# A change to a kernel

A Trainium2 kernel in raw Bass. Each change is traced through the code before it is run; then its result is given, and at the end why.

## The inputs

From the reference program:

~~~python
kernel_name = 'mk_lm_tower_d1_tok_ids512_r4_5c5a82'
~~~

The reference program's inputs, by name, type and shape:

~~~text
x: int32 [16, 512]
L0_tok_W: float32 [128, 50257]
L0_attn_W1: float32 [128, 10]
L0_attn_W2: float32 [10, 128]
L0_ffn_router_w1: float32 [128, 128]
L0_ffn_router_b1: float32 [128]
L0_ffn_router_w2: float32 [8, 128]
L0_ffn_router_b2: float32 [8]
L0_ffn_norm_s_w: float32 [128]
L0_ffn_norm_s_b: float32 [128]
L0_ffn_norm_t_w: float32 [128]
L0_ffn_norm_t_b: float32 [128]
L0_ffn_sp_in_w: float32 [4, 384, 128]
L0_ffn_sp_in_b: float32 [4, 384]
L0_ffn_sp_out_w: float32 [4, 128, 128]
L0_ffn_sp_out_b: float32 [4, 128]
L0_ffn_tq_w: float32 [4, 128, 128]
L0_ffn_tq_b: float32 [4, 128]
L0_ffn_tk_w: float32 [4, 128, 128]
L0_ffn_tk_b: float32 [4, 128]
L0_ffn_tv_w: float32 [4, 128, 128]
L0_ffn_tv_b: float32 [4, 128]
L0_ffn_tp_w: float32 [4, 128, 128]
L0_ffn_tp_b: float32 [4, 128]
L0_ffn_cross_in_w: float32 [384, 128]
L0_ffn_cross_in_b: float32 [384]
L0_ffn_cross_out_w: float32 [128, 128]
L0_ffn_cross_out_b: float32 [128]
L0_ffn_norm_mlp_w: float32 [128]
L0_ffn_norm_mlp_b: float32 [128]
L0_ffn_mlp_w1: float32 [512, 128]
L0_ffn_mlp_b1: float32 [512]
L0_ffn_mlp_w2: float32 [128, 512]
L0_ffn_mlp_b2: float32 [128]
~~~

## The kernel

This version passes the check below. Parts that the changes do not touch are left out, as marked.

~~~python
from contextlib import ExitStack
import concourse.bass as bass
from concourse import mybir
ALU = mybir.AluOpType
ACT = mybir.ActivationFunctionType
AX_X = mybir.AxisListType.X
F32 = mybir.dt.float32
BF16 = mybir.dt.bfloat16
I32 = mybir.dt.int32
U32 = mybir.dt.uint32
P = 128
B, T = 16, 512
NB = T // P
H, HD = 8, 16
K = 4
F = 4 * P
NPART = 3
Q_PARTS = (0, 0, 0, 1, 1, 2)
K_PARTS = (0, 1, 2, 0, 1, 0)
NPROD = len(Q_PARTS)
# ... lines 21 to 26 stand in the diff
SCALE_D = 512.0 ** -0.5
NEG = -1e30
EXP_AND_LN = 6
# ... lines 30 to 40 left out
TILES = H * NB
# ... lines 42 to 44 left out
W_Q, W_K, W_V, W_BQ, W_BK, W_BV = 0, P, 2 * P, 3 * P, 3 * P + 1, 3 * P + 2
# ... lines 46 to 53 left out
def exists(b):
    return not isinstance(b, int) or 0 <= b < B
# ... lines 56 to 62 left out
def desk_use(name, b):
    if name[0] in "qkv" and name[1] == "S" and isinstance(b, int) and b == 0:
# ... lines 65 to 68 left out
    if isinstance(i, int):
        return desk_count(i) + sum(exists(i + DESK_BATCH[u]) for u in order[:at])
    return DESK_FIRST + DESK_USES * (i - STEADY[0]) + at
def unit_no(kind, b):
    if kind == "C":
        return 3 * B - 1 if isinstance(b, int) and b == B - 1 else 3 * b + 4
    if isinstance(b, int) and b == 0:
        return "ST".index(kind)
    return 3 * b - 1 + "ST".index(kind)
def ring_place(kind, b, n, ring):
    steady = {"S": -1, "T": 0, "C": 4}
    u = unit_no(kind, b) if isinstance(b, int) else steady[kind] % 3
# ... lines 81 to 84 left out
def at_least(eng, sem, value):
    if not isinstance(value, int) or value > 0:
        eng.wait_ge(sem, value)
def program(nc, x_ids, table, w12, router_w1, router_b1, router_w2, router_b2, norms, s_in, s_out, t_in, t_out,
            c_in, c_out, c_bias, mlp_w1, mlp_b1, mlp_w2, mlp_b2, out):
    out_v = out.rearrange("b (n p) d -> b p n d", p=P)
    with ExitStack() as ctx:
        ident = ctx.enter_context(nc.sbuf_tensor("ident", [P, P], F32))
        low = ctx.enter_context(nc.sbuf_tensor("low", [P, 1], F32))
        high = ctx.enter_context(nc.sbuf_tensor("high", [P, 1], F32))
        eps_t = ctx.enter_context(nc.sbuf_tensor("eps_t", [P, NB], F32))
        minus_half = ctx.enter_context(nc.sbuf_tensor("minus_half", [P, NB], F32))
        norm_cols = ctx.enter_context(nc.sbuf_tensor("norm_cols", [P, 6], F32))
        expert = ctx.enter_context(nc.sbuf_tensor("expert", [1, 2 * B], I32))
        X = ctx.enter_context(nc.sbuf_tensor("X", [P, B * NB, P + 2], F32))
        xhatT = ctx.enter_context(nc.sbuf_tensor("xhatT", [P, B, T], F32))
        psum = ctx.enter_context(nc.psum_tensor("psum", [P, 8, 512], F32))
        scrap = ctx.enter_context(nc.sbuf_tensor("scrap", [1, 1], F32))
        shared = (scrap, ident, low, high, eps_t, minus_half, norm_cols, expert, X, xhatT, psum)
        embed_and_mix(nc, shared, x_ids, table, w12, router_w1, router_b1, router_w2, router_b2, norms, out_v)
        attend(nc, shared, s_in, s_out, t_in, t_out, c_in, c_out, c_bias)
        feed_forward(nc, shared, mlp_w1, mlp_b1, mlp_w2, mlp_b2, out_v)
def halves_of_pairs(eng, body, peeled, steady, last):
    for pair in range(peeled):
        body(2 * pair, 0)
        body(2 * pair + 1, 1)
    with eng.Fori(peeled, steady) as pair:
        body(2 * pair, 0)
        body(2 * pair + 1, 1)
    for pair in range(steady, last):
        body(2 * pair, 0)
        body(2 * pair + 1, 1)
def pair_of(b, odd):
    return b // 2 if isinstance(b, int) else (b - odd) // 2
def settle(nc, scrap):
    nc.vector.memset(scrap[:], 0.0)
def tokens(tile, b, n):
    return tile[:, bass.ds(NB * b + n, 1), 0:P].rearrange("p o d -> p (o d)")
def embed_and_mix(nc, shared, x_ids, table, w12, router_w1, router_b1, router_w2, router_b2, norms, out_v):
    scrap, ident, low, high, eps_t, minus_half, norm_cols, expert, X, xhatT, psum = shared
    with ExitStack() as ctx:
        def sb(name, shape, dt=F32):
            return ctx.enter_context(nc.sbuf_tensor(name, shape, dt))
# ... lines 128 to 134 stand in the diff
        rb2 = sb("rb2", [B, 2 * K])
        place = sb("place", [B, K])
        mean_col = sb("mean_col", [P, 1])
        h = sb("h", [P, B * NB, P])
# ... lines 139 to 145 stand in the diff
        rstd3_t = sb("rstd3_1", [P, NB])
        shift3 = sb("shift3", [P, NB])
        vare2 = sb("vare2", [P, NB])
        vare3 = sb("vare3_t", [P, NB])
# ... lines 150 to 156 stand in the diff
        ng = sb("ng", [B * NB // 2, 2, P])
        ng_r = sb("ng_r", [B * NB // 2, 2, P])
        ng_p = sb("ng_p", [B * NB // 2, 2, NPART, P], BF16)
# ... lines 160 to 163 left out
        rl = sb("rl", [B, 2 * K])
        rsc = sb("rsc", [B, 8])
        rex = sb("rex", [B, 2 * K])
# ... lines 167 to 185 stand in the diff
        neg_step = sem("neg_step")
        rows_in = [sem("rows_in0"), sem("rows_in1")]
        logits_in = sem("logits_in")
# ... lines 189 to 198 left out
        xh_ready = sem("xh_ready")
        turned2 = sem("turned2")
        xhatT_kept = sem("xhatT_kept")
# ... lines 202 to 237 stand in the diff
                    sp.wait_ge(h2_ready, b + 1)
                    sp.dma_start(out_v[bass.ds(b, 1), :, :, :].rearrange("b p n d -> p (b n) d"),
                                 h[:, bass.ds(NB * b, NB), :]).then_inc(h2_saved, 16)
# ... lines 241 to 245 left out
            def _(pool):
                nc.gpsimd.memset(ident[:], 0.0)
                nc.gpsimd.memset(mean_col[:], 1.0 / T)
                nc.gpsimd.memset(eps_t[:], EPS)
                nc.gpsimd.memset(minus_half[:], -0.5)
                nc.gpsimd.iota(place[:], pattern=[[1, K]], base=-K, channel_multiplier=0,
                               allow_small_or_imprecise_dtypes=True).then_inc(consts, 1)
# ... lines 253 to 259 stand in the diff
                    for n in range(NB):
                        nc.gpsimd.indirect_dma_start(
# ... lines 262 to 276 stand in the diff
                    nc.gpsimd.tensor_tensor(vare[:], mv[:, :, 1], eps_t[:], ALU.add).then_inc(var, 1)
                    pool.wait_ge(var, number + 1)
                    if used:
                        at_least(pool, used, number)
                    nc.gpsimd.tensor_tensor(rstd, vare[:], minus_half[:], ALU.pow).then_inc(done, 1)
# ... lines 282 to 286 left out
                halves_of_pairs(pool, roots, 1, B // 2, B // 2 + 1)
            @block.vector
            def _(dve):
                def statistics(source, b, six_ready, stats, mv):
# ... lines 291 to 295 left out
                    for n in range(NB):
                        last = nc.vector.bn_aggr(mv[:, n, :], six[:, n, :])
                    last.then_inc(stats, 1)
                def normalise(to, source, mv, rstd, done):
                    for n in range(NB):
                        last = nc.vector.tensor_scalar(to(n), source(n), mv[:, n, 0:1], rstd[:, n:n + 1],
# ... lines 302 to 309 stand in the diff
                nc.vector.tensor_scalar(low[:], high[:], -1.0, 1.0, ALU.mult, ALU.add)
                def negate(half):
                    dve.wait_ge(max_turned, half + 1)
                    nc.vector.tensor_scalar(ng[:, half, :], psum[0:B * NB // 2, MAXIMA, 0:P], -1.0, None, ALU.mult)\
                        .then_inc(neg_step, 1)
                    dve.wait_ge(neg_step, 5 * half + 1)
                    nc.vector.tensor_copy(ng_p[:, half, 0, :], ng[:, half, :]).then_inc(neg_step, 1)
                    dve.wait_ge(neg_step, 5 * half + 2)
                    nc.vector.tensor_tensor(ng_r[:, half, :], ng[:, half, :], ng_p[:, half, 0, :], ALU.subtract)\
                        .then_inc(neg_step, 1)
                    dve.wait_ge(neg_step, 5 * half + 3)
                    nc.vector.tensor_copy(ng_p[:, half, 1, :], ng_r[:, half, :]).then_inc(neg_step, 1)
                    dve.wait_ge(neg_step, 5 * half + 4)
# ... lines 323 to 354 stand in the diff
                        dve.wait_ge(summed, b + 1)
                        sums = psum[:, 4:6, :].rearrange("p a (c e) -> p a c e", c=2)
                        nc.vector.reciprocal(rsum[:].rearrange("p (a c) -> p a c", a=2), sums[:, :, :, P])\
                            .then_inc(recip, 1)
                        dve.wait_ge(recip, b + 1)
                        for n in range(NB):
                            last = nc.vector.scalar_tensor_tensor(
                                out=tokens(h, b, n), in0=sums[:, n // 2, n % 2, 0:P], scalar=rsum[:, n:n + 1],
                                in1=tokens(h, b, n), op0=ALU.mult, op1=ALU.add)
# ... lines 364 to 366 left out
                        statistics(lambda n: tokens(h, b, n), b, six2, stats2, mv2[:, odd, :, :])
                    if exists(b - 2):
                        dve.wait_ge(rstd3, b - 1)
                        at_least(dve, xh_ready, b - 2)
                        nc.vector.scalar_tensor_tensor(out=shift3[:], in0=mv3[:, :, 0], scalar=-1.0, in1=rstd3_t[:],
                                                       op0=ALU.mult, op1=ALU.mult).then_inc(shift_ready, 1)
                    if exists(b - 1):
# ... lines 374 to 376 left out
                        at_least(dve, x_stored, b - 2)
                        normalise(lambda n: xs[:, 1 - odd, n, :], lambda n: tokens(h, b - 1, n),
                                  mv2[:, 1 - odd, :, :], rstd2_t[:, 1 - odd, :], x_ready)
# ... lines 380 to 385 stand in the diff
                dve.wait_ge(r_pe, 2)
                nc.vector.tensor_tensor(rl[:], psum[0:B, 1, 0:2 * K], rb2[:], ALU.add).then_inc(r_dve, 1)
# ... lines 388 to 390 left out
                nc.vector.tensor_scalar(rsc[:, 1:2], rsc[:, 0:1], -1.0, None, ALU.mult).then_inc(r_dve, 1)
                dve.wait_ge(r_act, 2)
                nc.vector.reciprocal(rsc[:, 3:4], rsc[:, 2:3]).then_inc(r_dve, 1)
                dve.wait_ge(r_dve, 5)
                nc.vector.tensor_scalar(rl[:], rex[:], rsc[:, 3:4], None, ALU.mult).then_inc(r_dve, 1)
# ... lines 396 to 399 left out
                for a in range(2):
                    last = nc.vector.scalar_tensor_tensor(out=rpen[:, K * a:K * a + K], in0=rl[:, K * a:K * a + K],
                                                          scalar=rsc[:, 4 + a:5 + a], in1=place[:],
                                                          op0=ALU.is_ge, op1=ALU.mult)
# ... lines 404 to 407 left out
                dve.wait_ge(r_dve, 9)
                nc.vector.tensor_scalar(rid_i[:], rid[:], float(K), float(K - 1), ALU.add, ALU.min).then_inc(r_dve, 1)
# ... lines 410 to 435 stand in the diff
                    nc.scalar.activation(probs[:, odd, :, :], psum[:, 0:4, :], ACT.Exp, scale=SCALE_D).then_inc(exped, 1)
                def keep(b, odd):
                    act.wait_ge(x_ready, b + 1)
                    act.wait_ge(summed, b + 1)
                    nc.scalar.activation(X[:, bass.ds(NB * b, NB), 0:P], xs[:, odd, :, :], ACT.Copy).then_inc(x_stored, 1)
                    act.wait_ge(turned2, b + 1)
                    nc.scalar.activation(xhatT[:, bass.ds(b, 1), :].rearrange("p o t -> p (o t)"),
                                         psum[:, TURN, :], ACT.Copy).then_inc(xhatT_kept, 1)
                def again(b, odd):
                    act.wait_ge(shift_ready, b + 1)
                    at_least(act, turned2, b)
                    for n in range(NB):
                        last = nc.scalar.activation(xh[:, n, :], xs[:, odd, n, :], ACT.Identity,
                                                    bias=shift3[:, n:n + 1], scale=rstd3_t[:, n:n + 1])
                    last.then_inc(xh_ready, 1)
                def soften_and_keep(b, odd):
                    if exists(b + 1):
                        soften(b + 1, 1 - odd)
                    if exists(b - 3):
                        keep(b - 3, 1 - odd)
# ... lines 456 to 458 left out
                halves_of_pairs(act, soften_and_keep, 2, B // 2 - 1, B // 2 + 2)
                act.wait_ge(r_pe, 1)
                nc.scalar.activation(rh[:], psum[:, 0, 0:B], ACT.Gelu, bias=rb1[:]).then_inc(r_act, 1)
                act.wait_ge(r_dve, 4)
                nc.scalar.activation(rex[:], rl[:], ACT.Exp, bias=rsc[:, 1:2], accum_out=rsc[:, 2:3]).then_inc(r_act, 1)
            @block.tensor
# ... lines 465 to 512 stand in the diff
                                psum[:, 4 + n // 2, 256 * (n % 2):256 * (n % 2) + P + 1],
                                probs[:, odd, s, P * n:P * n + P],
                                X[:, bass.ds(NB * b + s, 1), 0:P + 1].rearrange("p o d -> p (o d)"),
                                start=(s == 0), stop=(s == NB - 1))
                    last.then_inc(summed, 1)
                def turn(b, odd):
                    pe.wait_ge(x_ready, b + 1)
                    for n in range(NB):
                        last = nc.tensor.matmul(psum[:, POOLED, bass.ds(b, 1)], xs[:, odd, n, :], mean_col[:],
# ... lines 522 to 525 left out
                    for n in range(NB):
                        last = nc.tensor.transpose(psum[:, TURN, P * n:P * n + P], xh[:, n, :], ident[:])
                    last.then_inc(turned2, 1)
                def mix_and_turn(b, odd):
                    if isinstance(b, int) and b == B // 2 - 3:
                        pe.wait_ge(rows_in[1], 16 * NPART)
                    if exists(b + 1):
                        logits(b + 1)
                    if exists(b):
                        mix(b, odd)
# ... lines 536 to 543 stand in the diff
                pe.wait_ge(exped, B)
                nc.tensor.matmul(psum[:, 0, 0:B], rw1[:], pooled[:], start=True, stop=True).then_inc(r_pe, 1)
                pe.wait_ge(r_act, 1)
                nc.tensor.matmul(psum[0:B, 1, 0:2 * K], rh[:], rw2[:], start=True, stop=True).then_inc(r_pe, 1)
def attend(nc, shared, s_in, s_out, t_in, t_out, c_in, c_out, c_bias):
    scrap, ident, low, high, eps_t, minus_half, norm_cols, expert, X, xhatT, psum = shared
    with ExitStack() as ctx:
        def sb(name, shape, dt=F32):
            return ctx.enter_context(nc.sbuf_tensor(name, shape, dt))
        def sem(name):
            return ctx.enter_context(nc.semaphore(name))
        KINDS = "STC"
# ... lines 556 to 564 left out
        mx = {k: sb(f"mx_{k}", [P, TILES]) for k in KINDS}
# ... lines 566 to 571 left out
        rem = [sb(f"rem_{c}", [P, T]) for c in "qk"]
        parts = [sb(f"parts_{c}", [P, NPART, T], BF16) for c in "qk"]
        ng = sb("ng2", [HALF, 2, P])
        ng_r = sb("ng2_r", [HALF, 2, P])
        ng_p = sb("ng2_p", [HALF, 2, NPART, P], BF16)
# ... lines 577 to 601 left out
        scored = sem("scored2")
        reduced = sem("reduced2")
        neg_step = [sem("neg_step0"), sem("neg_step1")]
# ... lines 605 to 607 left out
        cut, cut_seen = sem("cut"), sem("cut_seen")
# ... lines 609 to 620 left out
        def affine_no(i, slot):
            if isinstance(i, int) and i == B:
# ... lines 623 to 649 left out
            return P * (tile // 4 % NB) if kind == "T" else 0
# ... lines 651 to 684 left out
        with nc.Block() as block:
            @block.sync
            def _(sp):
                def weights(kind, b, tile, packs, done, use):
# ... lines 689 to 693 left out
                    sp.dma_start(tile[:], packs[bass.ds(e, 1), :, :].rearrange("o p n -> p (o n)")).then_inc(done, 16)
                def fold(b):
# ... lines 696 to 700 left out
                    sp.dma_start(w_fold[:], folds[:, bass.ds(e, 1), :].rearrange("p o n -> p (o n)")).then_inc(fold_in, 16)
                def stack(kind, b, c):
                    if exists(b):
                        if c == 0 and (not isinstance(b, int) or b >= 1):
                            sp.wait_ge(logits_in, TILES * (unit_no(kind, b - 1) + 1))
                        tile, order = ((qs[kind], Q_PARTS), (ks[kind], K_PARTS))[c]
                        for part, done in enumerate((hi_done, mid_done, lo_done)):
                            sp.wait_ge(done, 2 * unit_no(kind, b) + c + 1)
                            for g in range(NPROD):
                                if order[g] == part:
                                    sp.dma_start(tile[HD * g:HD * g + HD, :, :],
                                                 parts[c][:, part, :]).then_inc(stack_in[kind], 16)
                def rows(kind, b, half):
                    if not exists(b):
                        return
                    sp.wait_ge(neg_step[half], NEG_STEPS * (unit_no(kind, b) + 1))
# ... lines 717 to 742 left out
            def _(pool):
                def affine(to, b, norm, name):
# ... lines 745 to 747 left out
                    nc.gpsimd.tensor_tensor(scaled[:], xhatT[:, bass.ds(b, 1), :].rearrange("p o t -> p (o t)"), w,
                                            ALU.mult).then_inc(scaled_in, 1)
# ... lines 750 to 760 left out
                def split_high(kind, b, c):
                    if exists(b):
                        n = 2 * unit_no(kind, b) + c
                        pool.wait_ge(desk_free, desk_use("qk"[c] + kind, b) + 1)
                        if before(kind, b):
                            pk, pb = before(kind, b)
                            pool.wait_ge(stack_in[pk], 16 * 2 * NPROD * (pb + 1))
                        pool.sem_inc(split_seen, 1)
                        nc.gpsimd.tensor_copy(parts[c][:, 0, :], f32[c][:]).then_inc(hi_done, 1)
# ... lines 770 to 772 left out
                def split_low(kind, b, c):
                    if exists(b):
# ... lines 775 to 777 left out
                        nc.gpsimd.tensor_copy(parts[c][:, 1, :], rem[c][:]).then_inc(mid_done, 1)
# ... lines 779 to 781 left out
                def split_maxima(kind, b, half):
# ... lines 783 to 787 left out
                    if before(kind, b):
                        pk, pb = before(kind, b)
                        pool.wait_ge(rows_in[half][pk], 16 * NPART * (pb + 1))
# ... lines 791 to 863 left out
            def _(dve):
# ... lines 865 to 867 left out
                def reduce(kind, b, n):
                    u = unit_no(kind, b)
                    dve.wait_ge(scored, TILES * u + n + 1)
                    tile = psum[:, ring_place(kind, b, n, RL), :]
                    if kind == "T":
                        dve.sem_inc(scored_seen, 1)
                        last_key = P * (n % NB + 1)
                        nc.vector.tensor_tensor_reduce(tile[:, 0:last_key], tile[:, 0:last_key],
                                                       causal[:, T - last_key:T], 1.0, NEG, ALU.add, ALU.max,
                                                       mx[kind][:, n:n + 1]).then_inc(reduced, 1)
                    else:
                        nc.vector.tensor_reduce(mx[kind][:, n:n + 1], tile, AX_X, ALU.max, negate=True).then_inc(reduced, 1)
# ... lines 880 to 886 left out
                    nc.vector.tensor_scalar(ng[:, half, :], desk[0:HALF, 0:P], -1.0 if kind == "T" else 1.0, None, ALU.mult)\
                        .then_inc(desk_free, 1)
                def values(kind, b):
# ... lines 890 to 894 left out
                    for g in range(GQ):
                        last = nc.vector.tensor_tensor(
# ... lines 897 to 931 left out
                                nc.vector.scalar_tensor_tensor(out=t_outT[:], in0=desk, scalar=w_out["T"][:, O_B:O_B + 1],
                                                               in1=xres[:], op0=ALU.add, op1=ALU.add)\
# ... lines 934 to 951 left out
            def _(act):
                def project(kind, b, c):
# ... lines 954 to 958 left out
                    shift = w_fold[:, P:P + 1] if kind == "C" and c == 0 else w_in[kind][:, W_BQ + c:W_BQ + c + 1]
                    nc.scalar.activation(f32[c][:], desk, ACT.Identity, bias=shift)\
                        .then_inc(desk_free, 1)
                def exponential(kind, b, n):
# ... lines 963 to 967 left out
                    nc.scalar.activation(probs[:, group_place(kind, b, n // 4), n % 4, t0:T], psum[:, LOGITS + ring_place(kind, b, n, RC), t0:T], ACT.Exp,
                                         scale=SCALE).then_inc(exped, 1)
                def second_group(kind, b, step):
# ... lines 971 to 975 left out
                    else:
                        nc.scalar.activation(u_high[:], sums, ACT.Copy, scale=high[:]).then_inc(high_out, 1)
                def first_group(kind, b, step):
# ... lines 979 to 983 left out
                    else:
                        at_least(act, o_ready, u)
                        nc.scalar.activation(u_all[:], sums, ACT.Copy, scale=low[:]).then_inc(low_out, 1)
                def reciprocal(kind, b):
                    u = unit_no(kind, b)
                    act.wait_ge(swapped, u + 1)
                    at_least(act, o_ready, u)
                    nc.scalar.activation(s_recip[:], s_right[:], ACT.Exp, scale=-1.0).then_inc(recip, 1)
# ... lines 992 to 1014 left out
            def _(pe):
# ... lines 1016 to 1043 left out
                def score(kind, b, n):
                    u = unit_no(kind, b)
                    if n == 0:
                        pe.wait_ge(stack_in[kind], 16 * 2 * NPROD * (b + 1))
# ... lines 1048 to 1050 left out
                    nc.tensor.matmul(psum[:, ring_place(kind, b, n, RL), 0:keys], qs[kind][0:RA, hd, P * tb:P * tb + P],
                                     ks[kind][0:RA, hd, 0:keys], start=True, stop=True).then_inc(scored, 1)
                def turn_maxima(kind, b, half):
                    if not exists(b):
                        return
                    pe.wait_ge(reduced, TILES * unit_no(kind, b) + HALF * (half + 1))
# ... lines 1057 to 1059 left out
                def logits(kind, b, n):
                    u = unit_no(kind, b)
                    if n % HALF == 0:
                        pe.wait_ge(rows_in[n // HALF][kind], 16 * NPART * (b + 1))
# ... lines 1064 to 1066 left out
                    nc.tensor.matmul(psum[:, bank, t0:T], ks[kind][0:RB, hd, P * s:P * s + P],
                                     qs[kind][0:RB, hd, t0:T], start=True, stop=True).then_inc(logits_in, 1)
# ... lines 1069 to 1144 left out
def feed_forward(nc, shared, mlp_w1, mlp_b1, mlp_w2, mlp_b2, out_v):
    scrap, ident, low, high, eps_t, minus_half, norm_cols, expert, X, xhatT, psum = shared
    with ExitStack() as ctx:
        def sb(name, shape, dt=F32):
            return ctx.enter_context(nc.sbuf_tensor(name, shape, dt))
        def sem(name):
            return ctx.enter_context(nc.semaphore(name))
# ... lines 1152 to 1156 left out
        mv = sb("mv3", [P, NB, 2])
        vare = sb("vare3", [P, NB])
        rstd = sb("rstd3_t", [P, NB])
        xs = sb("xs3", [P, 2, NB, P])
# ... lines 1161 to 1165 left out
        loaded = sem("loaded3")
# ... lines 1167 to 1173 left out
        TURN, DOWN = (0, 6), (5, 7)
        with nc.Block() as block:
            @block.sync
            def _(sp):
                for tile, source in ((w1, mlp_w1), (b1, mlp_b1), (w2, mlp_w2), (b2, mlp_b2)):
                    sp.dma_start(tile[:], source).then_inc(loaded, 16)
                def fetch(b, odd):
                    sp.dma_start(h2[:, odd, :, :], out_v[bass.ds(b, 1), :, :, :].rearrange("b p n d -> p (b n) d"))\
                        .then_inc(h2_in[odd], 16)
# ... lines 1183 to 1199 left out
            def _(pool):
                def sequence(b, odd):
                    if exists(b):
                        pool.wait_ge(stats, b + 1)
                        nc.gpsimd.tensor_tensor(vare[:], mv[:, :, 1], eps_t[:], ALU.add).then_inc(var, 1)
                        pool.wait_ge(var, b + 1)
                        nc.gpsimd.tensor_tensor(rstd[:], vare[:], minus_half[:], ALU.pow).then_inc(root, 1)
                    if exists(b - 4):
                        c = b - 4
                        if isinstance(c, int) and c == 0:
                            pool.wait_ge(loaded, 64)
                        pool.wait_ge(h2_in[odd], 16 * pair_of(c, odd) + 16)
# ... lines 1212 to 1219 left out
            def _(dve):
# ... lines 1221 to 1229 left out
                def normalise(b, odd):
                    dve.wait_ge(stats, b + 1)
                    dve.wait_ge(root, b + 1)
                    at_least(dve, turned, b - 1)
                    for n in range(NB):
                        last = nc.vector.tensor_scalar(xs[:, odd, n, :], tokens(X, b, n), mv[:, n, 0:1], rstd[:, n:n + 1],
                                                       ALU.subtract, ALU.mult)
                    last.then_inc(normed, 1)
                def finish(b, odd):
                    dve.wait_ge(down_done, b + 1)
                    dve.wait_ge(base_b, b + 1)
                    at_least(dve, stored[odd], 16 * pair_of(b, odd))
                    nc.vector.tensor_tensor(y[:, odd, :, :], base[:], psum[:, DOWN[odd], :]
                                            .rearrange("p (n d) -> p n d", n=NB), ALU.add).then_inc(y_ready, 1)
                def scale_shift(b, odd):
                    dve.wait_ge(turned, b + 1)
                    at_least(dve, up_done, F // P * (b - 1))
                    nc.vector.tensor_scalar(hT[:, odd, :], psum[:, TURN[odd], :], norm_cols[:, 4:5], norm_cols[:, 5:6],
                                            ALU.mult, ALU.add).then_inc(hT_ready, 1)
                def stages(b, odd):
                    if exists(b):
                        normalise(b, odd)
# ... lines 1252 to 1258 left out
                halves_of_pairs(dve, stages, 3, B // 2 - 1, B // 2 + 2)
            @block.scalar
            def _(act):
# ... lines 1262 to 1264 left out
                act.wait_ge(loaded, 64)
                def gelu(b, odd):
                    at_least(act, down_done, b - 1)
                    for f in range(F // P):
                        act.wait_ge(up_done, F // P * b + f + 1)
                        nc.scalar.activation(gT[:, odd, f, :], psum[:, 1 + f, :], ACT.Gelu, bias=b1[:, f:f + 1])\
                            .then_inc(gelu_done, 1)
                halves_of_pairs(act, gelu, 1, B // 2, B // 2)
            @block.tensor
            def _(pe):
                pe.wait_ge(loaded, 64)
                def turn(b, odd):
                    pe.wait_ge(normed, b + 1)
                    at_least(pe, hT_ready, b - 1)
                    for n in range(NB):
                        last = nc.tensor.transpose(psum[:, TURN[odd], P * n:P * n + P], xs[:, odd, n, :], ident[:])
# ... lines 1281 to 1302 left out
                halves_of_pairs(pe, stages, 3, B // 2, B // 2 + 2)
def kernel(**inputs):
    import numpy as np
    from concourse import bacc
    from concourse.bass_utils import run_bass_kernel_spmd
    a = {k.removeprefix("L0_").removeprefix("ffn_"): np.asarray(v) for k, v in inputs.items()}
    rows = np.arange(P).reshape(GQ, 4, HD).transpose(1, 0, 2).reshape(P)
    mixed = np.arange(P).reshape(H, HD).T.reshape(P)
    def columns(*parts):
        return np.concatenate([p if p.ndim == 2 else p[:, None] for p in parts], axis=1)
    def spread(row):
        return np.broadcast_to(row, (P, P))
    def pack_in(wq, wk, wv, bq, bk, bv):
# ... lines 1316 to 1324 stand in the diff
        "w12": w12,
        "router_w1": a["router_w1"].T,
        "router_b1": a["router_b1"][:, None],
        "router_w2": a["router_w2"].T,
        "router_b2": np.broadcast_to(a["router_b2"], (B, 2 * K)),
        "norms": columns(a["norm_s_w"], a["norm_s_b"], a["norm_t_w"], a["norm_t_b"], a["norm_mlp_w"], a["norm_mlp_b"]),
        "s_in": np.stack([pack_in(*thirds(a["sp_in_w"][k]), *thirds(a["sp_in_b"][k])) for k in range(K)]),
        "s_out": np.stack([columns(a["sp_out_w"][k][:, rows], a["sp_out_b"][k]) for k in range(K)]),
        "t_in": np.stack([pack_in(a["tq_w"][k], a["tk_w"][k], a["tv_w"][k], a["tq_b"][k], a["tk_b"][k], a["tv_b"][k])
                          for k in range(K)]),
        "t_out": np.stack([columns(a["tp_w"][k].T[rows], a["tp_b"][k]) for k in range(K)]),
        "c_in": pack_in(*thirds(a["cross_in_w"]), *thirds(a["cross_in_b"])),
        "c_out": columns(a["cross_out_w"].T[rows], a["cross_out_b"]),
# ... lines 1338 to 1345 left out
    for name, value in given.items():
        arrays[f"in_{name}"] = np.ascontiguousarray(value)
# ... lines 1348 to 1352 left out
~~~

## The check

Each version is built for the chip and then run in the instruction-level simulator with its race detector on. The run must end, and the outputs must be finite and agree with the reference within bounds. A version can fail by a data race, a semaphore race, a deadlock, NaN or inf, wrong values, a read of memory that it has not written, or a refusal by the build. The simulator fills memory that was never written with NaN and refuses most reads of bytes that still belong to an earlier tile.

## Change 1, to the kernel above

~~~diff
--- before.py
+++ after.py
@@ -21,6 +21,10 @@
 NEG_STEPS = 4
 RA = NPROD * HD
 RB = RA + NPART
+D1 = 10
+KEYS_AT = P // 2
+RA1 = P // 2
+RB1 = RA1 + NPART
 GQ = H // 4
 EPS = 1e-5
 SCALE = HD ** -0.5
@@ -128,7 +132,7 @@
         def sem(name):
             return ctx.enter_context(nc.semaphore(name))
         ids = sb("ids", [P, B * NB], I32)
-        w12_t = sb("w12_t", [P, 64])
+        w12_t = sb("w12_t", [P, P])
         rw1 = sb("rw1", [P, P])
         rb1 = sb("rb1", [P, 1])
         rw2 = sb("rw2", [P, 2 * K])
@@ -139,7 +143,8 @@
         six = sb("six", [P, NB, 6])
         mv = sb("mv", [P, NB, 2])
         std = sb("std", [P, NB])
-        rstd = sb("rstd", [P, NB])
+        rstd = sb("rstd", [P, 2, NB])
+        shift = sb("shift", [P, 2, NB])
         mv2 = sb("mv2", [P, 2, NB, 2])
         rstd2_t = sb("rstd2_t", [P, 2, NB])
         mv3 = sb("mv3_t", [P, NB, 2])
@@ -150,7 +155,8 @@
         xs = sb("xs", [P, 2, NB, P])
         xh = sb("xh", [P, NB, P])
         xT = sb("xT", [P, T])
-        parts = sb("parts", [64, NPART, B, T], BF16)
+        part = [sb("part0", [P, T], BF16), sb("part1", [P, T], BF16)]
+        minus = sb("minus", [P, 2, P], BF16)
         qsd = sb("qsd", [P, B, T], BF16)
         ksd = sb("ksd", [P, B, T], BF16)
         mx = sb("mx", [P, B * NB])
@@ -167,19 +173,20 @@
         rpen = sb("rpen", [B, 2 * K])
         rid = sb("rid", [B, 2])
         rid_i = sb("rid_i", [B, 2], I32)
-        rem = xhatT[0:64, :, :]
+        ids_in = sem("ids_in")
         loaded = sem("loaded")
         consts = sem("consts")
+        minus_set = sem("minus_set")
         halves = sem("halves")
         got = [sem("got0"), sem("got1")]
-        six1, stats1, std1, rstd1 = sem("six1"), sem("stats1"), sem("std1"), sem("rstd1")
+        six1, stats1, std1, rstd1, shift1 = (sem(n) for n in ("six1", "stats1", "std1", "rstd1", "shift1"))
         normed1 = sem("normed1")
-        x_kept = sem("x_kept")
+        x_kept = [sem("x_kept0"), sem("x_kept1")]
         turned1 = sem("turned1")
         xT_ready = sem("xT_ready")
         lr_ready = sem("lr_ready")
-        lr_hi, lr_rem, lr_mid, lr_lo = (sem(n) for n in ("lr_hi", "lr_rem", "lr_mid", "lr_lo"))
-        stacked = sem("stacked")
+        part_ready, taken = [sem("hi_ready"), sem("mid_ready")], [sem("hi_taken"), sem("mid_taken")]
+        q_ready, k_ready = sem("q_ready"), sem("k_ready")
         scored = sem("scored")
         reduced = sem("reduced")
         max_turned = sem("max_turned")
@@ -202,36 +209,29 @@
         pooled_in = sem("pooled_in")
         r_pe, r_act, r_dve = sem("r_pe"), sem("r_act"), sem("r_dve")
         expert_in = sem("expert_in")
-        MAXIMA, LR, TURN, POOLED = 4, 5, 6, 7
-        LOADS = 7
-        HALF_AT = B
-        LO_LAG, SCORE_LAG, MAX_LAG = 4, 6, 7
+        MAXIMA, LR, TURN, POOLED = 4, (5, 7), 6, 7
+        LOADS = 6
+        HALF_AT = B // 2 + 4
+        TURN_LAG, PART_LAG, SCORE_LAG = 1, 2, 3
+        LATER = ((30, 60), (74, 94), (104, 114)), ((50, 60), (84, 94))
         with nc.Block() as block:
             @block.sync
             def _(sp):
-                sp.dma_start(ids[:], x_ids).then_inc(loaded, 16)
+                sp.dma_start(ids[:], x_ids).then_inc(ids_in, 16)
                 sp.dma_start(w12_t[:], w12).then_inc(loaded, 16)
                 sp.dma_start(rw1[:], router_w1).then_inc(loaded, 16)
                 sp.dma_start(rb1[:], router_b1).then_inc(loaded, 16)
                 sp.dma_start(rw2[:], router_w2).then_inc(loaded, 16)
                 sp.dma_start(rb2[:], router_b2).then_inc(loaded, 16)
                 sp.dma_start(norm_cols[:], norms).then_inc(loaded, 16)
-                def stack(pair):
-                    at_least(sp, stacked, 16 * 2 * NPROD * pair)
-                    sp.wait_ge(lr_lo, 2 * pair + 2)
-                    both = bass.ds(2 * pair, 2)
-                    for g in range(NPROD):
-                        sp.dma_start(qsd[HD * g:HD * g + HD, both, :], parts[0:HD, Q_PARTS[g], both, :])\
-                            .then_inc(stacked, 16)
-                        sp.dma_start(ksd[HD * g:HD * g + HD, both, :], parts[32:32 + HD, K_PARTS[g], both, :])\
-                            .then_inc(stacked, 16)
-                stack(0)
-                with sp.Fori(1, B // 2) as pair:
-                    stack(pair)
+                def keep(b, odd):
+                    sp.wait_ge(normed1, b + 1)
+                    sp.dma_start(X[:, bass.ds(NB * b, NB), 0:P], xs[:, odd, :, :]).then_inc(x_kept[odd], 16)
+                halves_of_pairs(sp, keep, 1, B // 2, B // 2)
                 for half in range(2):
                     sp.wait_ge(neg_step, 5 * half + 5)
                     for k in range(NPART):
-                        sp.dma_start(qsd[RA + k:RA + k + 1, B // 2 * half:B // 2 * half + B // 2, :]
+                        sp.dma_start(qsd[RA1 + k:RA1 + k + 1, B // 2 * half:B // 2 * half + B // 2, :]
                                      .rearrange("o b (n t) -> o (b n) t", t=P), ng_p[:, half, k, :])\
                             .then_inc(rows_in[half], 16)
                 with sp.Fori(0, B) as b:
@@ -253,7 +253,7 @@
                 pool.wait_ge(consts, 1)
                 nc.gpsimd.affine_select(out=ident[:], in_=ident[:], compare_op=ALU.not_equal, fill=1.0, base=0,
                                         pattern=[[-1, P]], channel_multiplier=1).then_inc(consts, 1)
-                pool.wait_ge(loaded, 16 * LOADS)
+                pool.wait_ge(ids_in, 16)
                 def fetch(b):
                     if b >= 2:
                         pool.wait_ge(got[b % 2], 64 * (b // 2))
@@ -262,15 +262,8 @@
                             h[:, NB * b + n, :], None, table,
                             bass.IndirectOffsetOnAxis(ap=ids[:, NB * b + n:NB * b + n + 1].bitcast(U32), axis=0),
                         ).then_inc(got[b % 2], 16)
-                def low_part(b):
-                    pool.wait_ge(lr_mid, b + 1)
-                    nc.gpsimd.tensor_tensor(parts[:, 2, b, :], rem[:, b, :], parts[:, 1, b, :], ALU.subtract)\
-                        .then_inc(lr_lo, 1)
-                for b in range(B + LO_LAG):
-                    if exists(b):
-                        fetch(b)
-                    if exists(b - LO_LAG):
-                        low_part(b - LO_LAG)
+                for b in range(B):
+                    fetch(b)
                 def root(stats, var, done, number, mv, vare, rstd, used=None):
                     pool.wait_ge(stats, number + 1)
                     at_least(pool, done, number)
@@ -302,8 +295,14 @@
                                                        ALU.subtract, ALU.mult)
                     last.then_inc(done, 1)
                 nc.vector.memset(X[:, :, P:P + 1], 1.0)
-                nc.vector.memset(ksd[RA:RA + 32, :, :], 1.0)
+                nc.vector.memset(minus[:], 0.0).then_inc(minus_set, 1)
                 dve.wait_ge(consts, 2)
+                dve.wait_ge(minus_set, 1)
+                for k, columns in enumerate(LATER):
+                    for a, e in columns:
+                        last = nc.vector.tensor_scalar(minus[:, k, a:e], ident[:, a:e], -1.0, None, ALU.mult)
+                last.then_inc(minus_set, 1)
+                nc.vector.memset(ksd[RA1:RA1 + 32, :, :], 1.0)
                 nc.vector.tensor_reduce(high[:], ident[:].rearrange("p (j r) -> p j r", r=32)[:, :, HD:32],
                                         mybir.AxisListType.XY, ALU.add).then_inc(halves, 1)
                 dve.wait_ge(halves, 1)
@@ -323,32 +322,33 @@
                     nc.vector.tensor_tensor(ng_p[:, half, 2, :], ng_r[:, half, :], ng_p[:, half, 1, :], ALU.subtract)\
                         .then_inc(neg_step, 1)
                 def first_norm(b, odd):
-                    if isinstance(b, int) and b == HALF_AT + 1:
+                    if isinstance(b, int) and b == HALF_AT:
                         negate(0)
                     if exists(b):
                         dve.wait_ge(got[odd], 64 * pair_of(b, odd) + 64)
                         settle(nc, scrap)
                         statistics(lambda n: tokens(h, b, n), b, six1, stats1, mv)
-                    if exists(b - MAX_LAG):
-                        for k in range(2):
-                            dve.wait_ge(scored, 2 * (b - MAX_LAG) + k + 1)
-                            nc.vector.tensor_reduce(mx[:, bass.ds(NB * (b - MAX_LAG) + 2 * k, 2)],
+                    for k in range(2):
+                        if exists(b - SCORE_LAG):
+                            c = b - SCORE_LAG
+                            dve.wait_ge(scored, 2 * c + k + 1)
+                            nc.vector.tensor_reduce(mx[:, bass.ds(NB * c + 2 * k, 2)],
                                                     psum[:, 2 * k:2 * k + 2, :], AX_X, ALU.max).then_inc(reduced, 1)
-                    if exists(b):
-                        dve.wait_ge(std1, b + 1)
-                        nc.vector.reciprocal(rstd[:], std[:]).then_inc(rstd1, 1)
-                        dve.wait_ge(stats1, b + 1)
-                        dve.wait_ge(rstd1, b + 1)
-                        at_least(dve, turned1, b - 1)
-                        at_least(dve, x_kept, b - 1)
-                        normalise(lambda n: xs[:, odd, n, :], lambda n: tokens(h, b, n), mv, rstd, normed1)
-                    if exists(b - 1):
-                        dve.wait_ge(lr_hi, b)
-                        nc.vector.tensor_tensor(rem[:, bass.ds(b - 1, 1), :].rearrange("p o t -> p (o t)"),
-                                                psum[0:64, LR, :],
-                                                parts[:, 0, bass.ds(b - 1, 1), :].rearrange("p o t -> p (o t)"),
-                                                ALU.subtract).then_inc(lr_rem, 1)
-                halves_of_pairs(dve, first_norm, (MAX_LAG + 1) // 2, B // 2, (B + MAX_LAG + 1) // 2)
+                        if k == 0 and exists(b):
+                            dve.wait_ge(std1, b + 1)
+                            at_least(dve, normed1, b - 1)
+                            nc.vector.reciprocal(rstd[:, odd, :], std[:]).then_inc(rstd1, 1)
+                            dve.wait_ge(stats1, b + 1)
+                            dve.wait_ge(rstd1, b + 1)
+                            nc.vector.scalar_tensor_tensor(out=shift[:, odd, :], in0=mv[:, :, 0], scalar=-1.0,
+                                                           in1=rstd[:, odd, :], op0=ALU.mult, op1=ALU.mult)\
+                                .then_inc(shift1, 1)
+                        if k == 0 and exists(b - PART_LAG):
+                            c = b - PART_LAG
+                            dve.wait_ge(taken[1], c + 1)
+                            nc.vector.tensor_copy(ksd[0:RA1, bass.ds(c, 1), :].rearrange("p o t -> p (o t)"),
+                                                  psum[KEYS_AT:P, LR[odd], :]).then_inc(k_ready, 1)
+                halves_of_pairs(dve, first_norm, 2, B // 2, (B + SCORE_LAG + 1) // 2)
                 negate(1)
                 def second_norms(b, odd):
                     if exists(b):
@@ -380,6 +380,9 @@
                         dve.wait_ge(x_ready, b)
                         settle(nc, scrap)
                         statistics(lambda n: xs[:, 1 - odd, n, :], b - 1, six3, stats3, mv3)
+                dve.wait_ge(x_kept[0], 8 * B)
+                dve.wait_ge(x_kept[1], 8 * B)
+                dve.wait_ge(turned1, B)
                 halves_of_pairs(dve, second_norms, 2, B // 2, B // 2 + 1)
                 dve.wait_ge(pooled_in, B)
                 nc.vector.tensor_copy(pooled[:], psum[:, POOLED, 0:B]).then_inc(r_dve, 1)
@@ -410,26 +413,36 @@
             @block.scalar
             def _(act):
                 def factors(b, odd):
+                    c = b - PART_LAG
+                    if exists(c):
+                        act.wait_ge(lr_ready, c + 1)
+                        at_least(act, taken[0], c)
+                        nc.scalar.activation(part[0][:], psum[:, LR[odd], :], ACT.Copy).then_inc(part_ready[0], 1)
+                    if exists(b - TURN_LAG):
+                        act.wait_ge(turned1, b - TURN_LAG + 1)
+                        at_least(act, lr_ready, b - TURN_LAG)
+                        nc.scalar.activation(xT[:], psum[:, TURN, :], ACT.Copy).then_inc(xT_ready, 1)
                     if exists(b):
                         act.wait_ge(stats1, b + 1)
                         at_least(act, rstd1, b)
                         nc.scalar.activation(std[:], mv[:, :, 1], ACT.Sqrt, bias=eps_t[:, 0:1]).then_inc(std1, 1)
-                    if exists(b - 1):
-                        act.wait_ge(lr_ready, b)
-                        nc.scalar.activation(parts[:, 0, bass.ds(b - 1, 1), :].rearrange("p o t -> p (o t)"),
-                                             psum[0:64, LR, :], ACT.Copy).then_inc(lr_hi, 1)
-                    if exists(b - 2):
-                        act.wait_ge(lr_rem, b - 1)
-                        nc.scalar.activation(parts[:, 1, bass.ds(b - 2, 1), :], rem[:, bass.ds(b - 2, 1), :], ACT.Copy)\
-                            .then_inc(lr_mid, 1)
+                    if exists(c):
+                        act.wait_ge(taken[0], c + 1)
+                        at_least(act, taken[1], c)
+                        nc.scalar.activation(part[1][:], psum[:, LR[odd], :], ACT.Copy).then_inc(part_ready[1], 1)
                     if exists(b):
-                        act.wait_ge(turned1, b + 1)
-                        at_least(act, lr_ready, b)
-                        nc.scalar.activation(xT[:], psum[:, TURN, :], ACT.Copy).then_inc(xT_ready, 1)
-                        act.wait_ge(normed1, b + 1)
-                        nc.scalar.activation(X[:, bass.ds(NB * b, NB), 0:P], xs[:, odd, :, :], ACT.Copy)\
-                            .then_inc(x_kept, 1)
-                halves_of_pairs(act, factors, 1, B // 2, B // 2 + 1)
+                        act.wait_ge(shift1, b + 1)
+                        at_least(act, turned1, b - 1)
+                        at_least(act, x_kept[odd], 16 * pair_of(b, odd))
+                        for n in range(NB):
+                            last = nc.scalar.activation(xs[:, odd, n, :], tokens(h, b, n), ACT.Identity,
+                                                        bias=shift[:, odd, n:n + 1], scale=rstd[:, odd, n:n + 1])
+                        last.then_inc(normed1, 1)
+                    if exists(c):
+                        act.wait_ge(taken[1], c + 1)
+                        nc.scalar.activation(qsd[0:RA1, bass.ds(c, 1), :].rearrange("p o t -> p (o t)"),
+                                             psum[0:RA1, LR[odd], :], ACT.Copy).then_inc(q_ready, 1)
+                halves_of_pairs(act, factors, 1, B // 2, (B + PART_LAG + 1) // 2)
                 def soften(b, odd):
                     act.wait_ge(logits_in, b + 1)
                     at_least(act, summed, b - 1)
@@ -465,48 +478,64 @@
             def _(pe):
                 pe.wait_ge(consts, 2)
                 pe.wait_ge(loaded, 16 * LOADS)
+                pe.wait_ge(minus_set, 2)
                 def turn_maxima(half):
                     pe.wait_ge(reduced, B * half + B)
                     at_least(pe, neg_step, 5 * half)
                     nc.tensor.transpose(psum[0:B * NB // 2, MAXIMA, 0:P],
                                         mx[:, B * NB // 2 * half:B * NB // 2 * (half + 1)], ident[:])\
                         .then_inc(max_turned, 1)
+                def scores(c, half):
+                    at_least(pe, reduced, 2 * c - 1 + half)
+                    for n in range(2 * half, 2 * half + 2):
+                        last = nc.tensor.matmul(
+                            psum[:, n, :], qsd[0:RA1, bass.ds(c, 1), P * n:P * n + P].rearrange("p o t -> p (o t)"),
+                            ksd[0:RA1, bass.ds(c, 1), :].rearrange("p o t -> p (o t)"), start=True, stop=True)
+                    last.then_inc(scored, 1)
+                def take(c, odd, k):
+                    pe.wait_ge(part_ready[k], c + 1)
+                    nc.tensor.matmul(psum[:, LR[odd], :], minus[:, k, :], part[k][:], start=False, stop=(k == 1),
+                                     skip_group_check=True).then_inc(taken[k], 1)
                 def factors(b, odd):
                     if isinstance(b, int) and b == HALF_AT:
                         turn_maxima(0)
-                    if exists(b - SCORE_LAG):
-                        c = b - SCORE_LAG
-                        pe.wait_ge(stacked, 16 * 2 * NPROD * (pair_of(c, odd) + 1))
+                    t, c, d = b - TURN_LAG, b - PART_LAG, b - SCORE_LAG
+                    if exists(t):
+                        pe.wait_ge(normed1, t + 1)
+                        at_least(pe, xT_ready, t)
                         for n in range(NB):
-                            if n % 2 == 0:
-                                at_least(pe, reduced, 2 * c - 1 + n // 2)
-                            last = nc.tensor.matmul(
-                                psum[:, n, :], qsd[0:RA, bass.ds(c, 1), P * n:P * n + P].rearrange("p o t -> p (o t)"),
-                                ksd[0:RA, bass.ds(c, 1), :].rearrange("p o t -> p (o t)"), start=True, stop=True)
-                            if n % 2 == 1:
-                                last.then_inc(scored, 1)
-                    if exists(b):
-                        pe.wait_ge(normed1, b + 1)
-                        at_least(pe, xT_ready, b)
-                        for n in range(NB):
-                            last = nc.tensor.transpose(psum[:, TURN, P * n:P * n + P], xs[:, odd, n, :], ident[:])
+                            last = nc.tensor.transpose(psum[:, TURN, P * n:P * n + P], xs[:, 1 - odd, n, :], ident[:])
                         last.then_inc(turned1, 1)
-                    if exists(b):
-                        pe.wait_ge(xT_ready, b + 1)
-                        at_least(pe, lr_rem, b)
-                        nc.tensor.matmul(psum[0:64, LR, :], w12_t[:], xT[:], start=True, stop=True).then_inc(lr_ready, 1)
-                halves_of_pairs(pe, factors, (SCORE_LAG + 1) // 2 + 1, B // 2, (B + SCORE_LAG + 1) // 2)
+                    if exists(d):
+                        pe.wait_ge(q_ready, d + 1)
+                        pe.wait_ge(k_ready, d + 1)
+                        scores(d, 0)
+                    if exists(c):
+                        take(c, odd, 0)
+                    if exists(t):
+                        pe.wait_ge(xT_ready, t + 1)
+                        at_least(pe, q_ready, t - 1)
+                        at_least(pe, k_ready, t - 1)
+                        nc.tensor.matmul(psum[:, LR[1 - odd], :], w12_t[:], xT[:], start=True, stop=False,
+                                         skip_group_check=True).then_inc(lr_ready, 1)
+                    if exists(c):
+                        take(c, odd, 1)
+                    if exists(d):
+                        scores(d, 1)
+                halves_of_pairs(pe, factors, 2, B // 2, (B + SCORE_LAG + 1) // 2)
                 turn_maxima(1)
                 def logits(b):
                     at_least(pe, exped, b)
                     for n in range(NB):
                         last = nc.tensor.matmul(
-                            psum[:, n, :], ksd[0:RB, bass.ds(b, 1), P * n:P * n + P].rearrange("p o t -> p (o t)"),
-                            qsd[0:RB, bass.ds(b, 1), :].rearrange("p o t -> p (o t)"), start=True, stop=True)
+                            psum[:, n, :], ksd[0:RB1, bass.ds(b, 1), P * n:P * n + P].rearrange("p o t -> p (o t)"),
+                            qsd[0:RB1, bass.ds(b, 1), :].rearrange("p o t -> p (o t)"), start=True, stop=True)
                     last.then_inc(logits_in, 1)
                 def mix(b, odd):
                     pe.wait_ge(exped, b + 1)
                     at_least(pe, h2_ready, b)
+                    if isinstance(b, int) and b == 0:
+                        pe.wait_ge(neg_step, 6)
                     for n in range(NB):
                         for s in range(NB):
                             last = nc.tensor.matmul(
@@ -536,8 +565,9 @@
                     if exists(b - 3):
                         turn(b - 3, 1 - odd)
                 pe.wait_ge(rows_in[0], 16 * NPART)
-                pe.wait_ge(x_kept, B)
-                pe.wait_ge(neg_step, 6)
+                pe.wait_ge(x_kept[0], 8 * B)
+                pe.wait_ge(x_kept[1], 8 * B)
+                pe.wait_ge(reduced, 2 * B)
                 logits(0)
                 halves_of_pairs(pe, mix_and_turn, 3, B // 2 - 1, B // 2 + 2)
                 pe.wait_ge(r_dve, 1)
@@ -1316,9 +1346,10 @@
         return columns(wq[mixed].T, wk[mixed].T, wv.T, bq[mixed], bk[mixed], spread(bv))
     def thirds(w):
         return w[0:P], w[P:2 * P], w[2 * P:3 * P]
-    w12 = np.zeros((P, 64), np.float32)
-    w12[:, 0:10] = a["attn_W1"]
-    w12[:, 32:42] = a["attn_W2"].T
+    w12 = np.zeros((P, P), np.float32)
+    for g in range(NPROD):
+        w12[:, D1 * g:D1 * g + D1] = a["attn_W1"]
+        w12[:, KEYS_AT + D1 * g:KEYS_AT + D1 * g + D1] = a["attn_W2"].T
     given = {
         "x_ids": np.asarray(a["x"]).reshape(B * NB, P).T,
         "table": a["tok_W"].T,
~~~

### Trace

1. The diff in order.
- Constants D1=10, KEYS_AT=64, RA1=64, RB1=67.
- `w12_t` becomes [P,P]; `rstd` becomes [P,2,NB]; `shift`, two bf16 `part` tiles and bf16 `minus` are new; `parts` and `rem` (an alias of `xhatT`) go.
- Semaphores: `ids_in`, `minus_set`, `shift1`, `x_kept[2]`, `part_ready`, `taken`, `q_ready`, `k_ready`.
- LR becomes banks 5 and 7, LOADS=6, HALF_AT=12, and lags are 1, 2, 3.
- SP: stacking goes, and `keep` copies xs to X by DMA.
- Pool: waits on `ids_in`; `low_part` goes.
- DVE: fills `minus`, memsets ksd rows 64..95, computes shift, copies keys; extra waits precede second_norms.
- ACT: two part copies, the turn copy, Sqrt, normalise, q copy.
- PE: `take` accumulates in PSUM; scores contract 64 rows; logits 67; waits change.
- Host: `w12` holds six replicas on each side.

2. Arithmetic. Groups g occupy columns 10g..10g+9, so 0..59 for queries and 64..123 for keys. Columns 60..63 and 124..127 are zero. Q_PARTS (0,0,0,1,1,2): the mid or low part is wanted in groups 3,4,5, columns 30..59, and low in 50..59. `LATER[0]` has (30,60) and for keys K_PARTS (0,1,2,0,1,0): later groups are 1,2,4, columns 74..93 and 104..113. `LATER[1]` is (50,60) and (84,94), group 2 of the keys. These match.

3. What the bank holds after each take: x, then x-hi where part ≥ 1, then x-hi-mid where part = 2. The q copy to bf16 rounds: part 0 gives hi, part 1 gives bf16(x-hi), part 2 gives bf16(x-hi-mid). `part[1]` is bf16 of the bank after take 0, which equals mid in later columns. For `minus[:,1]` the diagonal picks columns 50..59, which hold mid. The product -1 × bf16 in fp32 is exact. The matmul computes minus.T @ part; diagonal, so the transpose is itself. Correct.

4. PSUM flags. The first matmul has `start=True, stop=False`, all 128 partitions × 512 columns of LR[·]; takes have start=False on the same full bank. Does another start=True intervene in the bank? Banks 5 and 7 alternate: LR[odd] for c=b-2 has the parity of b; LR[1-odd] for t=b-1 has the parity of t. Batch 0: b=1, odd=1, LR[0]=5. At b=2 odd=0, take uses LR[0]=5. Consistent. Bank 4 (MAXIMA) and 6 (TURN) are separate. ACT reads mid-group after `taken`, which the Trainium skill's PSUM page allows when synchronised.

5. PE order per b: transpose(t), scores(d,0), take(c,0), LR matmul(t), take(c,1), scores(d,1). ACT order: part0(c), xT(t), Sqrt(b), part1(c), normalise(b), q(c). DVE: statistics(b), reduce(d,0), recip/shift(b), k copy(c), reduce(d,1).
Deadlock at b=3: t=2, c=1, d=0. ACT part0(1) needs lr_ready 2, made by PE at b=2. PE at b=2 transposes batch 1 (normed1 2, ACT b=1), take(0,0) waits part_ready[0]≥1 (ACT b=2 start), then LR matmul(1) waits xT_ready 2 (ACT b=2 second), then take(0,1) waits part_ready[1] 1, after taken[0] 1. DVE at b=2: reciprocal waits std1 3 from ACT; ACT Sqrt(2) waits stats1 3, DVE first. Normalise(2) waits shift1 3, DVE before its k copy. K copy(0) waits taken[1] 1, needing ACT part1(0), before normalise. At b=3 PE waits normed1 3, then q_ready 1 and k_ready 1, both from b=2. Reduce(0,0) at b=3 follows scores(0,0). DVE's reduce(0,0) precedes its reciprocal(3), while PE scores(0,0) needs only b=2 work. Reduce(0,1) needs scores(0,1), after take(1,1), which needs part1(1), after Sqrt(3), which needs stats(3). DVE's reciprocal and k copy precede it. No cycle.

6. Does score guard hold: scores(c,0) waits reduced ≥ 2c-1, i.e. half 0 of c-1; scores(c,1) waits 2c. Right.

7. LR overwrite: matmul for t waits q_ready and k_ready ≥ t-1, meaning batch t-2, the same bank, was copied. part0/part1 reads of t-2 precede q copy on ACT through taken. Part[0] reuse: taken[0]≥c. Part[1]: taken[1]≥c. xT reuse: lr_ready≥t. Good.

8. Bank collisions: after taken[1], ACT reads partitions 0..63 of LR and DVE reads 64..127, different quadrants. PE then writes the other bank. Reduce of banks 0–1 against scores in 2–3 is separate. MAXIMA bank 4 only: turn_maxima(0) at b=12 waits reduced ≥16, meaning batches 0..7. By PE b=12 start, reduce(8) has been issued at b=11. Fine. DVE negate(0) at b=12 start waits max_turned 1; PE needs only reduced 16. Halves: mx columns 0..31 are batches 0..7. Good. PE Fori: peeled 2, steady 8, so pairs 2..7 cover b=4..15 in the loop, with b a register. HALF_AT = 12 would then never satisfy `isinstance(b, int)`!

9. Test step 8's suspicion: `halves_of_pairs(pe, factors, 2, B // 2, (B + SCORE_LAG + 1) // 2)` peels pairs 0,1, loops 2..7, and last is (16+3+1)//2 = 10, so pairs 8,9 give b=16..19. HALF_AT = `B // 2 + 4`, B=16: 12. Inside the loop b is `2 * pair` with a register pair, not an int. So `turn_maxima(0)` on PE is never emitted, and `negate(0)` on DVE likewise is never emitted, for the DVE loop also peels 2 and runs to `B // 2`. Does second_norms or another line issue it? The old value was HALF_AT=B=16, which fell in the peeled tail; negate there stood at 17. Does B // 2 + 4 equal anything peeled: peeled values are 0..3 and 16..19. No. Whether Fori unrolls to Python ints is answered by `pair_of` and `exists`, which treat non-int b as the loop register.

10. Consequence. After the loop, DVE calls `negate(1)`: `dve.wait_ge(max_turned, 2)`. PE runs only `turn_maxima(1)`: it waits `reduced ≥ 32`, then `at_least(pe, neg_step, 5)`. neg_step is incremented only in negate, whose first increment needs max_turned ≥ 2. max_turned stays 0. PE waits on neg_step 5 and DVE waits on max_turned 2 for ever. SP also waits neg_step 5 for half 0.

11. Other places. X by DMA: x_kept per parity, keep waits normed1, and xs reuse waits `16*pair_of(b)` on its own parity; final 8*16=128=8*B. `rows_in` destination is rows 64..66 of qsd, each 0..63 written by ACT; ksd 64..95 memset 1.0. The `minus` and ksd partition starts 64 are quadrant starts. `tensor_scalar` writes `minus` after minus_set 1. `ident` is awaited by consts 2. ACT normalise reads h after stats1, itself after `got`. `eps_t` is read by the Sqrt after stats1, which follows DVE's consts wait. mv overwrite by statistics(b+1) against ACT's Sqrt and DVE's shift: lines 291 to 295 are left out; DVE's rstd1 wait implies std1 reached. The shift's read of mv is on DVE and its neighbour ordering lies partly in hidden lines. None of these stops the machine before the tail.

12. Forecast: numerics, banks and the part pipeline close, and any unseen hazard on mv is only possible. The missing first-half turn is certain on every schedule: PE and DVE should stand still after the factor loops, each waiting for the other's semaphore.

Verdict before the run: it deadlocks (chance of passing: 5 in 100).

### Result

The version deadlocked.

~~~text
DeadlockException: Deadlock detected!
simulate(): machine quiescent with 16 timeline(s) still parked — deadlock:
  core 0 I-1269: parked on SemWait { wait: SyncWait { sync_type: semaphore, id: 130, ant_name: Some("logits_in"), wait_mode: sem_ge_imm, wait_value: Some(1), wait_reg: None }, receive_overhead_ns: 8 }
  core 0 I-1639: parked on SemWait { wait: SyncWait { sync_type: semaphore, id: 127, ant_name: Some("neg_step"), wait_mode: sem_ge_imm, wait_value: Some(5), wait_reg: None }, receive_overhead_ns: 29 }
  core 0 I-350: parked on SemWait { wait: SyncWait { sync_type: semaphore, id: 137, ant_name: Some("stats2"), wait_mode: sem_ge_imm, wait_value: Some(1), wait_reg: None }, receive_overhead_ns: 35 }
  core 0 I-700: parked on SemWait { wait: SyncWait { sync_type: semaphore, id: 126, ant_name: Some("max_turned"), wait_mode: sem_ge_imm, wait_value: Some(2), wait_reg: None }, receive_overhead_ns: 7 }
[cut]
~~~

## Trying a fix

Steps 9 and 10 found it: I-700 is DVE's `negate(1)` parked on `max_turned` 2, and I-1639, on `neg_step` 5, is likely PE's `turn_maxima(1)`. The message is cut. Batch 12 needs an integer `b` on both engines; ending both loops at `HALF_AT // 2` keeps the early turn.

~~~diff
--- before.py
+++ after.py
@@ -349,5 +349,5 @@
                             nc.vector.tensor_copy(ksd[0:RA1, bass.ds(c, 1), :].rearrange("p o t -> p (o t)"),
                                                   psum[KEYS_AT:P, LR[odd], :]).then_inc(k_ready, 1)
-                halves_of_pairs(dve, first_norm, 2, B // 2, (B + SCORE_LAG + 1) // 2)
+                halves_of_pairs(dve, first_norm, 2, HALF_AT // 2, (B + SCORE_LAG + 1) // 2)
                 negate(1)
                 def second_norms(b, odd):
@@ -523,5 +523,5 @@
                     if exists(d):
                         scores(d, 1)
-                halves_of_pairs(pe, factors, 2, B // 2, (B + SCORE_LAG + 1) // 2)
+                halves_of_pairs(pe, factors, 2, HALF_AT // 2, (B + SCORE_LAG + 1) // 2)
                 turn_maxima(1)
                 def logits(b):
~~~

Pairs 6 to 9 become integers, so `b == 12` emits both halves of the handshake. `reduced` reaches 16 in DVE's batch 10, before PE's turn, and PE's batches up to 11 need nothing from DVE's batch 12. Bank 4 is apart from the open groups in banks 5 and 7. The factor loops have already run; the risk left is a race or wrong value in the later phases, which the first run never reached. Chance of passing: 86 in 100.

The patched version passed the check.

The run confirms that the factor loops, the early turn at batch 12 and the later phases pass together; the patched version was not run on a chip. The patch cures the fault and keeps `HALF_AT = B // 2 + 4`. It gives up two looped pairs per engine: `Fori` now covers pairs 2 to 5. "Pairs 6 to 9 become integers" is too wide: 6 and 7 do, while 8 and 9 already were. Neither hunk was tested alone.

## Why change 1 failed

The rule, from `halves_of_pairs` and the `isinstance(b, int)` gates: a step gated on a Python integer is emitted only where its iteration is peeled. Before the change, `HALF_AT = B` and the gate at `HALF_AT + 1` put both steps in the peeled tail.

A chip would hang as well: the emitted increments of `max_turned` and `neg_step` stand only in `turn_maxima(1)` and `negate(1)`, each behind one of the two waits. Not run.

The trace in hindsight. The trace's forecast was right, and for the real cause. Steps 9 and 10 decided it.

Step 11 is false where it says "The `minus` and ksd partition starts 64 are quadrant starts": `minus[:]` and `minus[:, k, a:e]` start at partition 0; of the two, only `ksd[RA1:RA1 + 32, :, :]` starts at 64. Nothing rests on it.

Step 8 is too strong where it says "By PE b=12 start, reduce(8) has been issued at b=11": the second reduce of batch 8 waits for PE's last scores of `b` 11, and PE's turn waits only for `reduced` 16. Nothing rests on this either, since `mx` columns 0 to 31 need only batches 0 to 7.

The doubt about `mv` in steps 11 and 12 rested partly on left-out lines. The patch leaves those accesses as they were and the patched version passes, so the checker has no objection there. The trace named no definite second fault.

To carry over. When a one-off step is gated by `isinstance(b, int) and b == CONST` and the constant or the peel counts change, list the peeled values of every engine's loop and check that the constant is among them, or its later waits have no producer.
